# A change to a kernel

A Trainium2 kernel in raw Bass. Each change is traced through the code before it is run; then its result is given, and at the end why.

## The inputs

From the reference program:

~~~python
kernel_name = 'mk_adaln_d1_jaxref_r8_fc2da2'
_drawn_inputs = setup_inputs
def setup_inputs(seed: int=0):
    np.random.seed(seed)
    _w = jnp.asarray
    def _L0_attn_setup():
        import math
        import jax, jax.numpy as jnp
        import numpy as np
        N_HEADS = 16
        LOCAL_HEADS = 8
        GLOBAL_HEADS = N_HEADS - LOCAL_HEADS
        WINDOW = 32
        NEG_INF = -1e+30
        key = jax.random.key(seed)
        ks = jax.random.split(key, 6)
        B, S, E = (1, 512, 128)
        inp = {'hidden_states': jax.random.normal(ks[0], (B, S, E), dtype=jnp.float32), 'Wq': jax.random.normal(ks[1], (E, E), dtype=jnp.float32) * (1.0 / math.sqrt(E)), 'Wk': jax.random.normal(ks[2], (E, E), dtype=jnp.float32) * (1.0 / math.sqrt(E)), 'Wv': jax.random.normal(ks[3], (E, E), dtype=jnp.float32) * (1.0 / math.sqrt(E)), 'Wo': jax.random.normal(ks[4], (E, E), dtype=jnp.float32) * (1.0 / math.sqrt(E)), 'bo': jnp.zeros((E,), dtype=jnp.float32)}
        return inp
    _L0_attn_in = _L0_attn_setup()
    def _L0_ffn_setup():
        import jax, jax.numpy as jnp
        import numpy as np
        E = 16
        H = 128
        F = 256
        TOP_K = 1
        B, S = (2, 128)
        key = jax.random.key(seed)
        ks = jax.random.split(key, 7)
        s = 0.02
        return {'hidden_states': jax.random.normal(ks[0], (B, S, H), jnp.float32), 'w_router': jax.random.normal(ks[1], (E, H), jnp.float32) * s, 'gate_up_proj': jax.random.normal(ks[2], (E, H, 2 * F), jnp.float32) * s, 'down_proj': jax.random.normal(ks[3], (E, F, H), jnp.float32) * s, 'w_gate': jax.random.normal(ks[4], (F, H), jnp.float32) * s, 'w_up': jax.random.normal(ks[5], (F, H), jnp.float32) * s, 'w_down': jax.random.normal(ks[6], (H, F), jnp.float32) * s}
    _L0_ffn_in = _L0_ffn_setup()
    _L0_c = _w((lambda *s: np.random.randn(*s).astype(np.float32) * 0.05)(4, 128))
    _L0_wmod = _w((lambda *s: np.random.randn(*s).astype(np.float32) * 0.05)(128, 6 * 128) * 128 ** (-0.5))
    _d = {'L0_attn_hidden_states': _L0_attn_in['hidden_states'], 'L0_attn_Wq': _L0_attn_in['Wq'], 'L0_attn_Wk': _L0_attn_in['Wk'], 'L0_attn_Wv': _L0_attn_in['Wv'], 'L0_attn_Wo': _L0_attn_in['Wo'], 'L0_attn_bo': _L0_attn_in['bo'], 'L0_ffn_w_router': _L0_ffn_in['w_router'], 'L0_ffn_gate_up_proj': _L0_ffn_in['gate_up_proj'], 'L0_ffn_down_proj': _L0_ffn_in['down_proj'], 'L0_ffn_w_gate': _L0_ffn_in['w_gate'], 'L0_ffn_w_up': _L0_ffn_in['w_up'], 'L0_ffn_w_down': _L0_ffn_in['w_down'], 'L0_c': _L0_c, 'L0_wmod': _L0_wmod}
    _x0 = _d['L0_attn_hidden_states']
    _d['L0_attn_hidden_states'] = jax.random.normal(jax.random.fold_in(jax.random.key(seed), 1), (4, 1024, 128), dtype=_x0.dtype)
    del _x0
    return _d
def setup_inputs(seed=0):
    import zlib
    import numpy as np
    out = dict(_drawn_inputs(seed))
    spreads = {'L0_attn_bo': (0.0, 0.324)}
    factors = {'L0_ffn_w_router': 8.0,
     'L0_ffn_gate_up_proj': 8.0,
     'L0_ffn_down_proj': 8.0,
     'L0_ffn_w_gate': 8.0,
     'L0_ffn_w_up': 8.0,
     'L0_ffn_w_down': 8.0}
    for name, (base, spread) in spreads.items():
        noise = np.random.default_rng([zlib.crc32(name.encode()), seed]).standard_normal(out[name].shape)
        drawn = base * np.exp(spread * noise) if base else spread * noise
        out[name] = jnp.asarray(drawn.astype(out[name].dtype))
    for name, factor in factors.items():
        out[name] = (out[name] * factor).astype(out[name].dtype)
    return out
~~~

## The kernel

This version passes the check below. Parts that the changes do not touch are left out, as marked.

~~~python
from contextlib import ExitStack
import concourse.bass as bass
from concourse import mybir
F32 = mybir.dt.float32
BF16 = mybir.dt.bfloat16
I32 = mybir.dt.int32
ALU = mybir.AluOpType
ACT = mybir.ActivationFunctionType
AX = mybir.AxisListType
P = 128
B, S, E = 4, 1024, 128
TPB = S // P
NT = B * TPB
H, D, WINDOW = 16, 8, 32
SCALE = D ** -0.5
NEG = -1e30
EPS = 1e-5
NE, F = 16, 256
NPART = 3
KS = NPART * NPART * D
KM = KS + NPART
VW = D + 1
UH = 8
# ... lines 24 to 29 stand in the diff
    with ctx:
        def sb(name, shape, dt=F32):
            return ctx.enter_context(nc.sbuf_tensor(name, shape, dt))
        def sem(name):
            return ctx.enter_context(nc.semaphore(name))
        psum = ctx.enter_context(nc.psum_tensor("psum", [P, 8, HALF], F32))
        q_parts_d = nc.dram_tensor("q_parts_d", [H, NPART, D, B * S], BF16, kind="Internal").ap()
        k_parts_d = nc.dram_tensor("k_parts_d", [H, NPART, D, B * S], BF16, kind="Internal").ap()
        v_d = nc.dram_tensor("v_d", [B, P, TPB * H * VW], F32, kind="Internal").ap()
        x_sb = sb("x_sb", [P, NT, E])
        ident = sb("ident", [P, P])
        identb = sb("identb", [P, P], BF16)
        mask_qk = sb("mask_qk", [P, P], BF16)
        mask_kq = sb("mask_kq", [P, P], BF16)
        mask_lq = sb("mask_lq", [P, TPB, 2 * WINDOW], BF16)
        mask_lk = sb("mask_lk", [P, 2, BAND], BF16)
        mod_cols = sb("mod_cols", [P, 4, B])
        mod_rows = sb("mod_rows", [P, B, 4, E])
        attn_sb = sb("attn_sb", [P, NT, E])
        work = sb("work", [P, 29000])
        setup(nc, sem, psum, work, x, x_sb, wqT, wkT, wvT, bo, cT, wmod, ident, identb, mask_qk, mask_kq,
              mask_lq, mask_lk, mod_cols, mod_rows, q_parts_d, k_parts_d, v_d)
        attention(nc, sem, psum, work, attn_sb, ident, identb, mask_qk, mask_kq, mask_lq, mask_lk, q_parts_d,
                  k_parts_d, v_d)
        sorted_d = nc.dram_tensor("sorted_d", [ET * P, E], F32, kind="Internal").ap()
        expert_d = nc.dram_tensor("expert_d", [ET * P, E], F32, kind="Internal").ap()
        feed_forward(nc, sem, psum, work, x_sb, attn_sb, ident, mod_cols, mod_rows, woT, wrT, gate_up, down, wgT,
                     wuT, wdT, sorted_d, expert_d, out)
def setup(nc, sem, psum, work, x, x_sb, wqT, wkT, wvT, bo, cT, wmod, ident, identb, mask_qk, mask_kq,
          mask_lq, mask_lk, mod_cols, mod_rows, q_parts_d, k_parts_d, v_d):
    at = [0]
    def part(n, dt=F32):
        a = work[:, at[0]:at[0] + n]
        at[0] += n
        return a
    wq_sb, wk_sb, wv_sb = part(E), part(E), part(E)
    wmod_sb = part(6 * E)
    bo_sb = part(E)
    c_sb, c_exp, c_silu = part(B), part(B), part(B)
    c_bc = part(B * P).rearrange("p (b m) -> p b m", b=B)
    sign = part(B * E).rearrange("p (b m) -> p b m", b=B)
    size = part(B * E).rearrange("p (b m) -> p b m", b=B)
    stats = part(TPB * 6).rearrange("p (t s) -> p t s", t=TPB)
    mv = part(TPB * 2).rearrange("p (t s) -> p t s", t=TPB)
# ... lines 74 to 76 left out
    xn = part(TPB * E).rearrange("p (t e) -> p t e", t=TPB)
# ... lines 78 to 82 left out
    s_wm, s_w, s_x, s_bo = sem("modulation_weights_in"), sem("projection_weights_in"), sem("x_in"), sem("bo_in")
# ... lines 84 to 89 left out
    s_xT, s_hT, s_modb = sem("x_transposed"), sem("hT_done"), sem("mod_b_copied")
# ... lines 91 to 96 left out
    with nc.Block() as block:
        @block.sync
        def _(sp):
            sp.sem_inc(s_stored, 16)
# ... lines 101 to 105 left out
            with sp.Fori(0, B) as b:
                sp.wait_ge(s_parts, b * 4 + 4)
                cols = bass.ds(b * S, S)
# ... lines 109 to 112 left out
                sp.dma_start(v_d[bass.ds(b, 1)].rearrange("o p n -> (o p) n"),
# ... lines 114 to 116 left out
        def _(pool):
            pool.dma_start(bo_sb, bo.partition_broadcast(P)).then_inc(s_bo, 16)
            pool.memset(ident[:, :], 0.0).then_inc(s_zero, 1)
# ... lines 120 to 126 left out
            for m in (ident, identb):
# ... lines 128 to 134 left out
            for j in range(P // WINDOW):
                rows = mask_lq[j * WINDOW:(j + 1) * WINDOW]
                pool.affine_select(out=rows, in_=rows, compare_op=ALU.is_ge, fill=NEG, base=0,
                                   pattern=[[0, TPB], [1, 2 * WINDOW]], channel_multiplier=-1).then_inc(s_const, 1)
                pool.wait_ge(s_const, 5 + 2 * j)
                pool.affine_select(out=rows, in_=rows, compare_op=ALU.is_ge, fill=NEG, base=WINDOW,
# ... lines 141 to 149 left out
            with pool.Fori(0, B) as b:
# ... lines 151 to 155 left out
            for b in range(B):
                pool.tensor_tensor(size[:, b, :], mod_rows[:, b, 0, :], bo_sb, ALU.mult).then_inc(s_bo_added, 1)
            pool.wait_ge(s_bo_added, B)
            for b in range(B):
                xb = x_sb[:, b * TPB:(b + 1) * TPB, :]
                pool.tensor_tensor(xb, xb, size[:, b, :].unsqueeze(1).broadcast_to([P, TPB, E]),
                                   ALU.add).then_inc(s_bo_added, 1)
        @block.scalar
        def _(act):
            act.sem_inc(s_hT, 2)
            act.sem_inc(s_v, 2)
            act.dma_start(wq_sb, wqT).then_inc(s_w, 16)
            act.dma_start(wk_sb, wkT).then_inc(s_w, 16)
            act.dma_start(wv_sb, wvT).then_inc(s_w, 16)
            act.wait_ge(s_wm, 32)
            act.activation(c_exp, c_sb, ACT.Exp, scale=-1.0).then_inc(s_cexp, 1)
            for b in range(B):
                act.wait_ge(s_rows, b + 1)
                act.activation(mod_rows[:, b], psum[:, b, :].rearrange("p (j e) -> p j e", j=4),
                               ACT.Copy).then_inc(s_rowsb, 1)
            with act.Fori(0, B) as b:
                act.wait_ge(s_modb, b + 1)
                for c in range(2):
# ... lines 179 to 181 left out
                    act.activation(hT[:, c * HALF:(c + 1) * HALF], psum[:, c, :], ACT.Identity,
                                   scale=mod_b[:, 1:2], bias=mod_b[:, 0:1]).then_inc(s_hT, 1)
                for w in range(2):
                    if w == 0:
                        act.wait_ge(s_stored, b * STORES + 16)
                    for c in range(2):
                        act.wait_ge(s_proj, b * 4 + w * 2 + c + 1)
                        act.activation(q_parts[:, w, 0, c * HALF:(c + 1) * HALF], psum[:, 2 + 2 * w + c, :], ACT.Copy,
                                       scale=SCALE if w == 0 else 1.0).then_inc(s_p1, 1)
                for c in range(2):
                    act.wait_ge(s_vproj, b * 2 + c + 3)
                    act.activation(v_sb[:, c * 4:(c + 1) * 4, :, 0:D],
                                   psum[:, 6 + c, :].rearrange("p (t h d) -> p t h d", t=4, h=H),
                                   ACT.Copy).then_inc(s_v, 1)
        @block.vector
        def _(dve):
            dve.sem_inc(s_rest, 4)
# ... lines 199 to 204 left out
            dve.tensor_tensor(c_silu, c_exp, c_sb, ALU.mult).then_inc(s_c, 1)
# ... lines 206 to 215 left out
            for j in (0, 3):
                g = mod_rows[:, :, j, :]
                dve.tensor_scalar(sign, g, 0.0, 2.0, ALU.is_ge, ALU.mult).then_inc(s_mod, 1)
# ... lines 219 to 221 left out
                dve.tensor_tensor(size, g, sign, ALU.mult).then_inc(s_mod, 1)
                dve.wait_ge(s_mod, n + 3)
                n += 3
                dve.scalar_tensor_tensor(out=g, in0=size, scalar=0.25, in1=sign, op0=ALU.max,
                                         op1=ALU.mult).then_inc(s_gate, 1)
                dve.wait_ge(s_gate, 1 if j == 0 else 2)
            with dve.Fori(0, B) as b:
                dve.wait_ge(s_x, B * 16)
                for t in range(TPB):
                    dve.bn_stats(stats[:, t, :], x_sb[:, bass.ds(b * TPB + t, 1), :].rearrange("p o e -> p (o e)")).then_inc(s_stat, 1)
                dve.wait_ge(s_hT, b * 2 + 2)
                dve.wait_ge(s_stat, b * TPB + TPB)
                dve.tensor_copy(mod_b, mod_cols[:, 0:2, bass.ds(b, 1)].rearrange("p j o -> p (j o)")).then_inc(s_modb, 1)
                for t in range(TPB):
                    dve.bn_aggr(mv[:, t, :], stats[:, t, :]).then_inc(s_ln, 1)
                dve.wait_ge(s_ln, b * TPB + TPB)
                dve.tensor_scalar(ve, mv[:, :, 1], EPS, None, ALU.add).then_inc(s_ve, 1)
                dve.wait_ge(s_rstd, b + 1)
                for t in range(TPB):
                    n = dve.tensor_scalar(xn[:, t, :], x_sb[:, bass.ds(b * TPB + t, 1), :].rearrange("p o e -> p (o e)"),
                                          mv[:, t, 0:1], rstd[:, t:t + 1], ALU.subtract, ALU.mult)
                n.then_inc(s_xn, 1)
                for w in range(2):
                    for c in range(2):
# ... lines 246 to 248 left out
                        dve.scalar_tensor_tensor(out=rest[:, w, cols], in0=psum[:, 2 + n, :],
                                                 scalar=SCALE if w == 0 else 1.0, in1=q_parts[:, w, 0, cols],
                                                 op0=ALU.mult, op1=ALU.subtract).then_inc(s_rest, 1)
# ... lines 252 to 257 left out
        def _(pe):
            pe.sem_inc(s_vproj, 2)
            pe.wait_ge(s_wm, 32)
            pe.wait_ge(s_c, 4)
            for n, j in enumerate((0, 1, 3, 4)):
                mm = pe.matmul(psum[:, 4, n * B:(n + 1) * B], wmod_sb[:, j * E:(j + 1) * E], c_silu, start=True, stop=True)
            mm.then_inc(s_cols, 1)
            pe.wait_ge(s_c, 5)
            for b in range(B):
                pe.matmul(psum[:, b, :], c_bc[:, b, :], wmod_sb[:, 2 * E:6 * E], start=True, stop=True).then_inc(s_rows, 1)
            pe.wait_ge(s_const, 1)
            pe.wait_ge(s_w, 48)
            pe.wait_ge(s_rowsb, B)
            pe.wait_ge(s_mod, 1)
            with pe.Fori(0, B) as b:
                pe.wait_ge(s_xn, b + 1)
                for c in range(2):
                    for t in range(4):
                        mm = pe.transpose(psum[:, c, t * P:(t + 1) * P], xn[:, c * 4 + t, :], ident[:, :])
                    mm.then_inc(s_xT, 1)
                for w, wt in enumerate((wq_sb, wk_sb)):
                    for c in range(2):
                        if w == 0:
                            pe.wait_ge(s_hT, b * 2 + c + 3)
# ... lines 282 to 322 left out
        for part in range(parts):
# ... lines 324 to 346 left out
def attention(nc, sem, psum, work, attn_sb, ident, identb, mask_qk, mask_kq, mask_lq, mask_lk, q_parts_d,
              k_parts_d, v_d):
    at = [0]
    def part(n, dt=F32):
        a = work[:, at[0]:at[0] + n]
        at[0] += n
        return a
# ... lines 354 to 382 left out
    def over_slots(eng, slot):
        with eng.Fori(0, B - 1) as b:
# ... lines 385 to 388 left out
    with nc.Block() as block:
        @block.sync
        def _(sp):
            def load(b, u, quad):
                h0, to = 4 * (u + NU * quad), slice(4 * quad, 4 * quad + 4)
                cols = bass.ds(b * S, S)
                def parts(of, i0, i1):
                    return of[h0:h0 + 4, i0:i1, :, cols].rearrange("h i d s -> (i d) h s")
                for r in range(NPART):
                    row = r * NPART * D
                    sp.dma_start(q_rep[u][row:row + NPART * D, to, :], parts(q_parts_d, 0, NPART)).then_inc(s_load[u][quad], 16)
                    cut = row + (NPART - r) * D
                    sp.dma_start(k_rep[u][row:cut, to, :], parts(k_parts_d, r, NPART)).then_inc(s_load[u][quad], 16)
                    if r:
                        sp.dma_start(k_rep[u][cut:row + NPART * D, to, :], parts(k_parts_d, 0, r)).then_inc(s_load[u][quad], 16)
                vals = v_d[bass.ds(b, 1)].rearrange("o p (t h w) -> (o p) t h w", t=TPB, h=H)
                sp.dma_start(v_u[u][:, :, to, :], vals[:, :, h0:h0 + 4, :]).then_inc(s_load[u][quad], 16)
            def rows(u, quad, unit):
# ... lines 407 to 411 left out
            for u in range(NU):
                for quad in (G, L):
                    load(0, u, quad)
            for quad in (G, L):
                rows(0, quad, 0)
            def slot(b, u, s, more):
                if not isinstance(b, int):
                    sp.wait_ge(s_weigh, s * STEPS + TPB + 2)
                    load(b + 1, u, G)
                if more:
                    rows(1 - u, G, s + 1)
                if not isinstance(b, int):
                    sp.wait_ge(s_weigh, s * STEPS + STEPS + 2)
                    load(b + 1, u, L)
                if more:
                    rows(1 - u, L, s + 1)
# ... lines 428 to 431 left out
        def _(pool):
# ... lines 433 to 447 left out
            with pool.Fori(0, B * NU) as unit:
# ... lines 449 to 451 left out
        def _(act):
            act.sem_inc(s_exp, 2)
            act.sem_inc(s_out_free, 1)
            def slot(b, u, s, more):
                n = r = turned = 0
                for step in slot_steps(more):
# ... lines 458 to 481 left out
                    elif step[0] == "out":
                        act.wait_ge(s_weigh, s * STEPS + (step[1] + 1) * TPB + 2)
                        act.wait_ge(s_ring, RING_A + s * RING + turned)
                        act.activation(o_sb, psum[:, 6:8, :].rearrange("p a q -> p (a q)"), ACT.Copy).then_inc(s_out_free, 1)
            over_slots(act, slot)
        @block.vector
        def _(dve):
# ... lines 489 to 491 left out
            dve.sem_inc(s_ring_free, 2)
            def run(step, u, s, n, pair):
                kind = step[0]
                bank = psum[:, 4 + pair]
# ... lines 496 to 507 left out
                elif kind == "turn_m":
# ... lines 509 to 513 left out
                    dve.sem_inc(s_ring_free, 1)
            def after(step, s, n):
# ... lines 516 to 519 left out
                elif step == ("max_l", 3):
                    dve.wait_ge(s_ring_free, n + 3)
                    dve.sem_inc(s_max[L], 1)
# ... lines 523 to 527 left out
            def slot(b, u, s, more):
                n = 0
                for step in slot_steps(more):
# ... lines 531 to 534 left out
                    elif step[0] == "turn_o":
# ... lines 536 to 542 left out
                        dve.tensor_tensor(
                            attn_sb[:, bass.ds(b * TPB + 4 * c, 4), h0 * D:(h0 + 4) * D].rearrange("p t (h d) -> p t h d", h=4),
                            bank[:, :, :, 0:D], inv[c].unsqueeze(3).broadcast_to([P, 4, 4, D]),
                            ALU.mult).then_inc(s_ring_free, 1)
# ... lines 547 to 549 left out
        def _(pe):
            def ring_bank(n, pair):
                pe.wait_ge(s_ring_free, n + 1)
                return psum[:, 4 + pair]
            def run(step, u, batch, unit, n, pair):
# ... lines 555 to 559 left out
                if kind == "turn_m":
                    quad = step[1]
                    pe.wait_ge(s_mparts[quad], unit + 1)
                    bank = ring_bank(n, pair)
# ... lines 564 to 566 left out
                bank = ring_bank(n, pair)
# ... lines 568 to 590 left out
            pe.sem_inc(s_weigh, 2)
# ... lines 592 to 596 left out
            def slot(b, u, s, more):
                n = r = 0
                for step in slot_steps(more):
# ... lines 600 to 648 left out
                                               probs[kb % 2][:, h, q0 - kb * P:q0 - kb * P + w], start=kb == 0,
                                               stop=kb == (3 if half == 0 else 7), skip_group_check=True)
                        mm.then_inc(s_weigh, 1)
                    elif kind == "weigh_l":
                        kt = step[1]
                        pe.wait_ge(s_exp, s * SCORES + 24 + kt + 1 + 2)
                        if kt == 0:
                            pe.wait_ge(s_out_free, s * 2 + 2)
                        end = min(kt * P + BAND, S)
                        for half in range(2):
                            q0, q1 = max(kt * P, half * HALF), min(end, (half + 1) * HALF)
                            if q1 <= q0:
                                continue
                            first = kt == 0 or (half == 1 and kt == 3)
                            for h in range(4):
                                mm = pe.matmul(psum[32 * h:32 * h + VW, 6 + half, q0 - half * HALF:q1 - half * HALF],
                                               v_u[u][:, kt, 4 + h, :], probs[kt % 2][:, h, q0 - kt * P:q1 - kt * P],
                                               start=first, stop=True, skip_group_check=True)
                        mm.then_inc(s_weigh, 1)
                    elif kind == "turn_o":
                        _, quad, c = step
                        pe.wait_ge(s_out_free, s * 2 + quad + 2)
                        bank = ring_bank(RING_A + s * RING + r, r % 2)
                        for t in range(4):
                            mm = pe.transpose(bank[:, t * P:(t + 1) * P], o_sb[:, (4 * c + t) * P:(4 * c + t + 1) * P], ident[:, :])
                        mm.then_inc(s_ring, 1)
                        r += 1
                    elif kind in ("max_g", "max_l", "turn_m"):
                        run(step, 1 - u, b + u, s + 1, RING_A + s * RING + r, r % 2)
                        r += 1
            over_slots(pe, slot)
def feed_forward(nc, sem, psum, work, x_sb, attn_sb, ident, mod_cols, mod_rows, woT, wrT, gate_up, down, wgT,
                 wuT, wdT, sorted_d, expert_d, out):
    at = [0]
    def part(n, dt=F32):
        a = work[:, at[0]:at[0] + n]
        at[0] += n
        return a
# ... lines 687 to 694 stand in the diff
    stats = part(4 * 6).rearrange("p (t s) -> p t s", t=4)
    mv = part(4 * 2).rearrange("p (t s) -> p t s", t=4)
    half_neg, ve, rstd, mod_b = part(4), part(4), part(4), part(2)
    x2 = part(HALF).rearrange("p (t e) -> p t e", t=4)
    h2m, cb_row = part(HALF), part(E)
    logits = part(NT * NE).rearrange("p (t e) -> p t e", t=NT)
    zeros = part(8 * E)
    top, gate_of, best, pos_f, pos = part(NT), part(NT), part(NT), part(NT), part(NT).bitcast(I32)
    pick = part(NT * NE).rearrange("p (t e) -> p t e", t=NT)
    pick_b = part(NT * NE // 2).bitcast(BF16).rearrange("p (t e) -> p t e", t=NT)
    lower = part(NE)
    steps_of = part(NT)
    tri16 = part(NE * NE).rearrange("p (e f) -> p e f", e=NE)
    before = part(P // 2).bitcast(BF16)
    ones = part(P // 2).bitcast(BF16)
    slots = part(ET)
    count, tiles, ends, starts = part(NE), part(NE), part(NE), part(NE)
# ... lines 712 to 733 stand in the diff
    s_stage, s_aT, s_attnT, s_y = sem("attn_staged"), sem("attn_turned"), sem("attnT_ready"), sem("attn_projected")
    s_gated, s_x2 = sem("attn_gated"), sem("x2_ready")
    s_stat, s_aggr, s_ve, s_rstd, s_xn = (sem("stats2_done"), sem("aggr2_done"), sem("ve2_done"), sem("rstd2_done"),
                                          sem("xn2_done"))
    s_modb = sem("mod2_copied")
    s_xT, s_h2T, s_h2m, s_h2 = sem("xn2_turned"), sem("h2T_ready"), sem("h2_scaled"), sem("h2_ready")
    s_log, s_logs = sem("logits_summed"), sem("logits_copied")
    s_gate, s_up, s_silu, s_act = sem("gate_ready"), sem("up_ready"), sem("silu_ready"), sem("act_ready")
    s_dn, s_dng, s_x3 = sem("shared_ready"), sem("shared_gated"), sem("x3_ready")
    with nc.Block() as block:
        @block.sync
        def _(sp):
            sp.dma_start(wo_sb, woT).then_inc(s_w, 16)
            sp.dma_start(wr_sb, wrT).then_inc(s_w, 16)
# ... lines 748 to 761 stand in the diff
            pool.memset(zeros, 0.0).then_inc(s_zero, 1)
            pool.memset(half_neg, -0.5).then_inc(s_zero, 1)
            pool.wait_ge(s_zero, 2)
            with pool.Fori(0, B) as b:
                for c in range(2):
                    n = b * 2 + c
                    pool.wait_ge(s_ve, n + 1)
                    pool.tensor_tensor(rstd, ve, half_neg, ALU.pow).then_inc(s_rstd, 1)
                    pool.wait_ge(s_xn, n + 1)
                    pool.tensor_tensor(h2m.rearrange("p (t e) -> p t e", t=4), xn.rearrange("p (t e) -> p t e", t=4),
                                       cb_row.unsqueeze(1).broadcast_to([P, 4, E]), ALU.mult).then_inc(s_h2m, 1)
        @block.scalar
        def _(act):
            act.sem_inc(s_h2T, 1)
            with act.Fori(0, B) as b:
                for c in range(2):
                    n = b * 2 + c
                    act.activation(stage.rearrange("p (t e) -> p t e", t=4), attn_sb[:, bass.ds(b * TPB + 4 * c, 4), :],
                                   ACT.Copy).then_inc(s_stage, 1)
                    act.wait_ge(s_aT, n + 1)
                    act.activation(attnT, psum[:, 0, :], ACT.Copy).then_inc(s_attnT, 1)
                    act.wait_ge(s_xT, n + 1)
                    act.wait_ge(s_modb, b * 2 + 1)
                    act.activation(h2T, psum[:, 2, :], ACT.Identity, scale=mod_b[:, 1:2], bias=mod_b[:, 0:1])\
                        .then_inc(s_h2T, 1)
                    act.wait_ge(s_gate, n + 1)
                    act.wait_ge(s_act, n + 1)
                    act.activation(silu, psum[:, 4:6, :], ACT.Silu).then_inc(s_silu, 1)
        @block.vector
        def _(dve):
            dve.sem_inc(s_act, 1)
            dve.sem_inc(s_dng, 1)
            with dve.Fori(0, B) as b:
                for c in range(2):
                    n = b * 2 + c
                    x4 = x_sb[:, bass.ds(b * TPB + 4 * c, 4), :]
                    tmp4 = tmp.rearrange("p (t e) -> p t e", t=4)
                    def row(j):
                        return mod_rows[:, bass.ds(b, 1), j, :].broadcast_to([P, 4, E])
                    if c == 0:
                        dve.wait_ge(s_h2T, n + 1)
                        dve.tensor_copy(mod_b, mod_cols[:, 2:4, bass.ds(b, 1)].rearrange("p j o -> p (j o)")).then_inc(s_modb, 1)
                        dve.tensor_copy(cb_row, mod_rows[:, bass.ds(b, 1), 2, :].rearrange("p o e -> p (o e)")).then_inc(s_modb, 1)
                    dve.wait_ge(s_y, n + 1)
                    dve.tensor_tensor(tmp4, psum[:, 1, :].rearrange("p (t e) -> p t e", t=4), row(0), ALU.mult).then_inc(s_gated, 1)
# ... lines 807 to 809 left out
                    for t in range(4):
                        dve.bn_stats(stats[:, t, :], x2[:, t, :]).then_inc(s_stat, 1)
                    dve.wait_ge(s_stat, n * 4 + 4)
                    dve.tensor_copy(ve, stats[:, :, 0]).then_inc(s_aggr, 1)
                    for t in range(4):
                        dve.bn_aggr(mv[:, t, :], stats[:, t, :]).then_inc(s_aggr, 1)
                    dve.wait_ge(s_aggr, n * 5 + 5)
                    dve.tensor_scalar(ve, mv[:, :, 1], EPS, None, ALU.add).then_inc(s_ve, 1)
                    dve.wait_ge(s_rstd, n + 1)
                    for t in range(4):
                        st = dve.tensor_scalar(xn[:, t * E:(t + 1) * E],
                                               x2[:, t, :], mv[:, t, 0:1], rstd[:, t:t + 1], ALU.subtract, ALU.mult)
                    st.then_inc(s_xn, 1)
                    dve.wait_ge(s_h2m, n + 1)
                    dve.tensor_tensor(attn_sb[:, bass.ds(b * TPB + 4 * c, 4), :], h2m.rearrange("p (t e) -> p t e", t=4),
                                      row(1), ALU.add).then_inc(s_h2, 1)
                    dve.wait_ge(s_log, n + 1)
                    dve.tensor_copy(logits[:, bass.ds(b * TPB + 4 * c, 4), :],
                                    psum[:, 3, 0:4 * NE].rearrange("p (t e) -> p t e", t=4)).then_inc(s_logs, 1)
                    dve.wait_ge(s_up, n + 1)
                    dve.wait_ge(s_silu, n + 1)
                    dve.tensor_tensor(act_s, psum[:, 6:8, :], silu, ALU.mult).then_inc(s_act, 1)
                    dve.wait_ge(s_dn, n + 1)
                    dve.tensor_tensor(tmp4, psum[:, 0, :].rearrange("p (t e) -> p t e", t=4), row(3), ALU.mult).then_inc(s_dng, 1)
# ... lines 834 to 837 left out
        def _(pe):
            pe.wait_ge(s_w, 80)
            with pe.Fori(0, B) as b:
                for c in range(2):
# ... lines 842 to 845 left out
                    for t in range(4):
                        mm = pe.transpose(psum[:, 0, tile[t]], stage[:, tile[t]], ident[:, :])
                    mm.then_inc(s_aT, 1)
                    pe.wait_ge(s_attnT, n + 1)
                    for t in range(4):
                        mm = pe.matmul(psum[:, 1, tile[t]], attnT[:, tile[t]], wo_sb, start=True, stop=True)
                    mm.then_inc(s_y, 1)
                    pe.wait_ge(s_xn, n + 1)
                    for t in range(4):
                        mm = pe.transpose(psum[:, 2, tile[t]], xn[:, tile[t]], ident[:, :])
                    mm.then_inc(s_xT, 1)
                    pe.wait_ge(s_h2T, n + 2)
                    for t in range(4):
                        mm = pe.matmul(psum[:, 3, t * NE:(t + 1) * NE], h2T[:, tile[t]], wr_sb, start=True, stop=True)
                    mm.then_inc(s_log, 1)
                    for f in range(2):
                        mm = pe.matmul(psum[:, 4 + f, :], wg_sb[:, f * P:(f + 1) * P], h2T, start=True, stop=True)
                    mm.then_inc(s_gate, 1)
                    for f in range(2):
                        mm = pe.matmul(psum[:, 6 + f, :], wu_sb[:, f * P:(f + 1) * P], h2T, start=True, stop=True)
                    mm.then_inc(s_up, 1)
                    pe.wait_ge(s_act, n + 2)
                    for t in range(4):
                        for f in range(2):
                            mm = pe.matmul(psum[:, 0, tile[t]], act_s[:, f, tile[t]], wd_sb[:, f, :], start=f == 0, stop=f == 1)
                    mm.then_inc(s_dn, 1)
def route(nc, sem, psum, attn_sb, sorted_d, logits, top, gate_of, best, pos_f, pos, pick, pick_b, lower, steps_of,
          tri16, before, ones, slots, count, tiles, ends, starts, cmp, expert_f, expert):
# ... lines 874 to 877 left out
    with nc.Block() as block:
        @block.gpsimd
        def _(pool):
            small = dict(allow_small_or_imprecise_dtypes=True)
            pool.iota(lower, pattern=[[-1, NE]], base=NE, channel_multiplier=0, **small).then_inc(s_c, 1)
            pool.iota(steps_of, pattern=[[P, NT]], base=0, channel_multiplier=0, **small).then_inc(s_c, 1)
            pool.iota(slots, pattern=[[1, ET]], base=0, channel_multiplier=0, **small).then_inc(s_c, 1)
# ... lines 885 to 888 left out
            pool.affine_select(out=tri16, in_=tri16, compare_op=ALU.is_ge, fill=0.0, base=0,
                               pattern=[[1, NE], [-1, NE]], channel_multiplier=0).then_inc(s_c, 1)
# ... lines 891 to 893 left out
            for t in range(NT):
                if t % TPB == 0:
                    pool.wait_ge(s_scaled, t // TPB + 1)
                pool.indirect_dma_start(sorted_d[:, :], bass.IndirectOffsetOnAxis(ap=pos[:, t:t + 1], axis=0),
# ... lines 898 to 904 left out
        def _(dve):
# ... lines 906 to 910 left out
            shape = [P, NT, NE]
# ... lines 912 to 915 left out
            then(dve.tensor_tensor(pick, pick, lower.unsqueeze(1).broadcast_to(shape), ALU.mult))
# ... lines 917 to 920 left out
            dve.wait_ge(s_sig, 1)
            for b in range(B):
                rows = attn_sb[:, b * TPB:(b + 1) * TPB, :]
                dve.tensor_tensor(rows, rows, gate_of[:, b * TPB:(b + 1) * TPB].unsqueeze(2).broadcast_to([P, TPB, E]),
                                  ALU.mult).then_inc(s_scaled, 1)
            dve.wait_ge(s_counts, 1)
            then(dve.tensor_reduce(count, psum[:, 1, :].rearrange("p (t e) -> p e t", t=NT), AX.X, ALU.add))
            cmp_n = cmp[:, 0:NE * NT].rearrange("p (e n) -> p e n", e=NE)
            then(dve.tensor_tensor(cmp_n, count.unsqueeze(2).broadcast_to([P, NE, NT]),
                                   steps_of.unsqueeze(1).broadcast_to([P, NE, NT]), ALU.is_gt))
            then(dve.tensor_reduce(tiles, cmp_n, AX.X, ALU.add))
            cmp_e = cmp[:, 0:NE * NE].rearrange("p (e f) -> p e f", e=NE)
            then(dve.tensor_tensor(cmp_e, tri16, tiles.unsqueeze(1).broadcast_to([P, NE, NE]), ALU.mult))
            then(dve.tensor_reduce(ends, cmp_e, AX.X, ALU.add))
            then(dve.tensor_tensor(starts, ends, tiles, ALU.subtract))
            then(dve.tensor_scalar(starts, starts, float(P), None, ALU.mult))
            dve.wait_ge(s_places, 1)
            placed = cmp[:, 0:NT * NE].rearrange("p (t e) -> p t e", t=NT)
            then(dve.tensor_tensor(placed, psum[:, 0, :].rearrange("p (t e) -> p t e", t=NT),
                                   starts.unsqueeze(1).broadcast_to(shape), ALU.add))
            then(dve.tensor_tensor(placed, placed, pick, ALU.mult))
            then(dve.tensor_reduce(pos_f, placed, AX.X, ALU.add))
            dve.tensor_copy(pos, pos_f).then_inc(s_pos, 1)
            cmp_s = cmp.rearrange("p (s e) -> p s e", s=ET)
            then(dve.tensor_tensor(cmp_s, slots.unsqueeze(2).broadcast_to([P, ET, NE]),
                                   ends.unsqueeze(1).broadcast_to([P, ET, NE]), ALU.is_ge))
            then(dve.tensor_reduce(expert_f, cmp_s, AX.X, ALU.add))
            then(dve.tensor_scalar(expert_f, expert_f, float(NE - 1), None, ALU.min))
            then(dve.tensor_copy(expert, expert_f))
        @block.tensor
        def _(pe):
            pe.wait_ge(s_c, 8)
            pe.wait_ge(s_pick, 1)
            flat = pick_b.rearrange("p t e -> p (t e)")
            pe.matmul(psum[:, 1, :], ones, flat, start=True, stop=True).then_inc(s_counts, 1)
            pe.matmul(psum[:, 0, :], before, flat, start=True, stop=False)
            for t in range(NT - 1):
# ... lines 958 to 1078 stand in the diff
    with nc.Block() as block:
        @block.gpsimd
        def _(pool):
            for t in range(NT):
                pool.indirect_dma_start(attn_sb[:, t, :], None, expert_d[:, :],
                                        bass.IndirectOffsetOnAxis(ap=pos[:, t:t + 1], axis=0)).then_inc(s_got, 16)
                if t % 4 == 3:
                    pool.wait_ge(s_got, 16 * (t + 1))
        @block.vector
        def _(dve):
            for g in range(NT // 4):
                y = attn_sb[:, 4 * g:4 * g + 4, :]
                x4 = x_sb[:, 4 * g:4 * g + 4, :]
                dve.wait_ge(s_got, 64 * (g + 1))
                dve.tensor_tensor(y, y, mod_rows[:, g // 2:g // 2 + 1, 3, :].broadcast_to([P, 4, E]), ALU.mult).then_inc(s_gated, 1)
                dve.wait_ge(s_gated, g + 1)
                dve.tensor_tensor(x4, x4, y, ALU.add).then_inc(s_sum, 1)
        @block.sync
        def _(sp):
            for g in range(NT // 4):
                sp.wait_ge(s_sum, g + 1)
                sp.dma_start(out_v[:, 4 * g:4 * g + 4, :], x_sb[:, 4 * g:4 * g + 4, :]).then_inc(s_out, 16)
            sp.wait_ge(s_out, 16 * (NT // 4))
def kernel(L0_attn_hidden_states, L0_attn_Wq, L0_attn_Wk, L0_attn_Wv, L0_attn_Wo, L0_attn_bo, L0_ffn_w_router,
           L0_ffn_gate_up_proj, L0_ffn_down_proj, L0_ffn_w_gate, L0_ffn_w_up, L0_ffn_w_down, L0_c, L0_wmod):
    import numpy as np
    import concourse.bacc as bacc
    from concourse import mybir as mb
    from concourse.bass_utils import run_bass_kernel_spmd as run
    given = [
        ("x", L0_attn_hidden_states), ("wqT", np.transpose(L0_attn_Wq)), ("wkT", np.transpose(L0_attn_Wk)),
        ("wvT", np.transpose(L0_attn_Wv)), ("woT", np.transpose(L0_attn_Wo)), ("bo", L0_attn_bo),
        ("wrT", np.transpose(L0_ffn_w_router)), ("gate_up", L0_ffn_gate_up_proj), ("down", L0_ffn_down_proj),
        ("wgT", np.transpose(L0_ffn_w_gate)), ("wuT", np.transpose(L0_ffn_w_up)), ("wdT", np.transpose(L0_ffn_w_down)),
        ("cT", np.transpose(L0_c)), ("wmod", L0_wmod),
    ]
    nc = bacc.Bacc("TRN2", target_bir_lowering=False, num_devices=1)
    arrays, args = {}, []
# ... lines 1117 to 1120 left out
    out = nc.dram_tensor("out_dram", (B, S, E), F32, kind="ExternalOutput").ap()
# ... lines 1122 to 1124 left out
~~~

## The check

Each version is built for the chip and then run in the instruction-level simulator with its race detector on. The run must end, and the outputs must be finite and agree with the reference within bounds. A version can fail by a data race, a semaphore race, a deadlock, NaN or inf, wrong values, a read of memory that it has not written, or a refusal by the build. The simulator fills memory that was never written with NaN and refuses most reads of bytes that still belong to an earlier tile. The race detector takes semaphore waits and drains, with what follows from them, as order. Queue order serves between TensorE's matmuls and transposes, except in the row-tile case below; on another engine it does not order a compute instruction's write after an earlier compute instruction's read, whatever the distance. It also counts as data races, when nothing orders them, two engines on one PSUM bank and 32-partition quadrant, reads included; two matmuls from different row tiles of one tiling mode into one bank and quadrant; and two Pool instructions in which different Q7 cores both read or both write the same 16 partitions, the cores being counted from each operand's start partition. A wait on an engine's compute instruction covers its earlier compute instructions. Most reads of SBUF or PSUM bytes last written under another tensor's name are refused, padding included.

## Change 1, to the kernel above

~~~diff
--- before.py
+++ after.py
@@ -24,6 +24,7 @@
 NU = 2
 BAND = P + WINDOW
 ET = NT + NE
+WE = 2 * F + 2 * E
 HALF = 512
 def adaln_kernel(nc, x, wqT, wkT, wvT, woT, bo, wrT, gate_up, down, wgT, wuT, wdT, cT, wmod, out):
     ctx = ExitStack()
@@ -687,8 +688,7 @@
     wo_sb, wr_sb = part(E), part(NE)
     wg_sb, wu_sb = part(F), part(F)
     wd_sb = part(2 * E).rearrange("p (c e) -> p c e", c=2)
-    gu_sb = part(NE * 2 * F)
-    dn_sb = part(NE * 2 * E)
+    w_all = part(NE * WE)
     stage, attnT, xn, h2T, tmp = part(HALF), part(HALF), part(HALF), part(HALF), part(HALF)
     silu = part(2 * HALF).rearrange("p (c s) -> p c s", c=2)
     act_s = part(2 * HALF).rearrange("p (c s) -> p c s", c=2)
@@ -712,22 +712,21 @@
     cmp = part(ET * NE)
     expert_f = part(ET)
     expert = part(ET).bitcast(I32)
-    h_in = [part(P) for _ in range(2)]
+    h_in = [part(P) for _ in range(4)]
     h_inT = [part(P) for _ in range(2)]
-    w_gu = [part(2 * F) for _ in range(2)]
-    w_dn = [part(2 * E) for _ in range(2)]
+    w_tile = [part(WE) for _ in range(2)]
     silu_e = [part(2 * P) for _ in range(2)]
     act_e = [part(2 * P) for _ in range(2)]
     y_out = [part(P) for _ in range(2)]
     dense(nc, sem, psum, x_sb, attn_sb, ident, mod_cols, mod_rows, woT, wrT, gate_up, down, wgT, wuT, wdT, sorted_d,
-          wo_sb, wr_sb, wg_sb, wu_sb, wd_sb, gu_sb, dn_sb, stage, attnT, xn, h2T, tmp, silu, act_s, stats, mv,
+          wo_sb, wr_sb, wg_sb, wu_sb, wd_sb, w_all, stage, attnT, xn, h2T, tmp, silu, act_s, stats, mv,
           half_neg, ve, rstd, mod_b, logits, zeros, x2, h2m, cb_row)
     route(nc, sem, psum, attn_sb, sorted_d, logits, top, gate_of, best, pos_f, pos, pick, pick_b, lower, steps_of,
           tri16, before, ones, slots, count, tiles, ends, starts, cmp, expert_f, expert)
-    experts(nc, sem, psum, ident, sorted_d, expert_d, gu_sb, dn_sb, expert, h_in, h_inT, w_gu, w_dn, silu_e, act_e, y_out)
+    experts(nc, sem, psum, ident, sorted_d, expert_d, w_all, expert, h_in, h_inT, w_tile, silu_e, act_e, y_out)
     combine(nc, sem, x_sb, attn_sb, mod_rows, pos, expert_d, out)
 def dense(nc, sem, psum, x_sb, attn_sb, ident, mod_cols, mod_rows, woT, wrT, gate_up, down, wgT, wuT, wdT, sorted_d,
-          wo_sb, wr_sb, wg_sb, wu_sb, wd_sb, gu_sb, dn_sb, stage, attnT, xn, h2T, tmp, silu, act_s, stats, mv,
+          wo_sb, wr_sb, wg_sb, wu_sb, wd_sb, w_all, stage, attnT, xn, h2T, tmp, silu, act_s, stats, mv,
           half_neg, ve, rstd, mod_b, logits, zeros, x2, h2m, cb_row):
     s_w, s_ew = sem("dense_weights_in"), sem("expert_weights_in")
     s_zero, s_zeroed = sem("dense_zeros_made"), sem("sorted_rows_zeroed")
@@ -748,14 +747,16 @@
             sp.dma_start(wg_sb, wgT).then_inc(s_w, 16)
             sp.dma_start(wu_sb, wuT).then_inc(s_w, 16)
             sp.dma_start(wd_sb, wdT.rearrange("(c p) e -> p c e", p=P)).then_inc(s_w, 16)
-            sp.dma_start(gu_sb.rearrange("p (e f) -> p e f", e=NE), gate_up.rearrange("e h f -> h e f")).then_inc(s_ew, 16)
-            sp.dma_start(dn_sb.rearrange("p (e c h) -> p e c h", e=NE, c=2),
-                         down.rearrange("e (c p) h -> p e c h", p=P)).then_inc(s_ew, 16)
+            w_e = w_all.rearrange("p (e w) -> p e w", e=NE)
+            sp.dma_start(w_e[:, :, 0:2 * F], gate_up.rearrange("e h f -> h e f")).then_inc(s_ew, 16)
+            for f in range(2):
+                sp.dma_start(w_e[:, :, 2 * F + f * E:2 * F + (f + 1) * E],
+                             down[:, f * P:(f + 1) * P, :].rearrange("e p h -> p e h")).then_inc(s_ew, 16)
             sp.wait_ge(s_zero, 2)
             for n in range(ET // 8):
                 sp.dma_start(sorted_d[n * 8 * P:(n + 1) * 8 * P, :].rearrange("(p r) e -> p (r e)", p=P),
                              zeros).then_inc(s_zeroed, 16)
-            sp.wait_ge(s_ew, 32)
+            sp.wait_ge(s_ew, 48)
             sp.wait_ge(s_zeroed, 16 * (ET // 8))
         @block.gpsimd
         def _(pool):
@@ -958,121 +959,125 @@
                 mm = pe.matmul(psum[:, 0, (t + 1) * NE:], ones, pick_b[:, t:t + 1, :].broadcast_to([P, NT - 1 - t, NE]),
                                start=False, stop=t == NT - 2)
             mm.then_inc(s_places, 1)
-def experts(nc, sem, psum, ident, sorted_d, expert_d, gu_sb, dn_sb, expert, h_in, h_inT, w_gu, w_dn, silu_e, act_e, y_out):
-    s_in = [sem("even_rows_in"), sem("odd_rows_in")]
-    s_turn, s_hT = sem("rows_turned"), sem("rowsT_ready")
-    s_wgu, s_wdn = sem("gate_up_copied"), sem("down_copied")
+def experts(nc, sem, psum, ident, sorted_d, expert_d, w_all, expert, h_in, h_inT, w_tile, silu_e, act_e, y_out):
+    s_in = [sem(f"rows{i}_in") for i in range(4)]
+    s_turn, s_hT, s_w = sem("rows_turned"), sem("rowsT_ready"), sem("expert_weights_copied")
     s_gu, s_silu, s_act = sem("expert_gate_up_ready"), sem("expert_silu_ready"), sem("expert_act_ready")
-    s_y, s_yout, s_st = sem("expert_rows_ready"), sem("expert_rows_copied"), sem("expert_rows_stored")
+    s_y, s_yout = sem("expert_rows_ready"), sem("expert_rows_copied")
+    s_st = [sem("even_expert_rows_stored"), sem("odd_expert_rows_stored")]
+    LOOPS = ET // 4 - 1
     with nc.Block() as block:
         @block.sync
         def _(sp):
-            sp.sem_inc(s_st, 16)
-            def load(n, p):
-                sp.wait_ge(s_turn, n + 1)
-                sp.dma_start(h_in[p], sorted_d[bass.ds(n * P, P), :]).then_inc(s_in[p], 16)
-            def store(n, p):
-                sp.wait_ge(s_yout, n + 3)
-                sp.dma_start(expert_d[bass.ds(n * P, P), :], y_out[p]).then_inc(s_st, 16)
-            load(0, 0)
-            load(1, 1)
-            with sp.Fori(0, ET // 2 - 1) as i:
-                for p in range(2):
-                    load(i * 2 + p + 2, p)
-                    store(i * 2 + p, p)
-            store(ET - 2, 0)
-            store(ET - 1, 1)
-            sp.wait_ge(s_st, 16 * ET + 16)
+            def load(n, q):
+                sp.dma_start(h_in[q], sorted_d[bass.ds(n * P, P), :]).then_inc(s_in[q], 16)
+            for q in range(4):
+                load(q, q)
+            with sp.Fori(0, LOOPS) as i:
+                for q in range(4):
+                    sp.wait_ge(s_turn, i * 4 + q + 1)
+                    load(i * 4 + q + 4, q)
         @block.scalar
         def _(act):
-            act.sem_inc(s_wdn, 1)
-            act.sem_inc(s_yout, 2)
-            def copy_weights(n, p):
-                e = act.value_load(expert[0:1, bass.ds(n, 1)], min_val=0, max_val=NE - 1)
-                act.wait_ge(s_y, n + 1)
-                act.activation(w_dn[p], dn_sb[:, bass.ds(e * 2 * E, 2 * E)], ACT.Copy).then_inc(s_wdn, 1)
-            def turn(n, p):
-                act.wait_ge(s_turn, n + 3)
+            for st in s_st:
+                act.sem_inc(st, 16)
+            def turn(n, q):
+                act.wait_ge(s_turn, n + 1)
                 act.wait_ge(s_gu, n + 1)
-                act.activation(h_inT[p], psum[:, p, 0:P], ACT.Copy).then_inc(s_hT, 1)
-            def silu(n, p):
+                act.activation(h_inT[q % 2], psum[:, q % 2, 0:P], ACT.Copy).then_inc(s_hT, 1)
+            def silu(n, q):
                 act.wait_ge(s_gu, n + 3)
                 act.wait_ge(s_act, n + 1)
-                act.activation(silu_e[p], psum[:, 2 + p, 0:2 * P], ACT.Silu).then_inc(s_silu, 1)
-            def copy_out(n, p):
+                act.activation(silu_e[q % 2], psum[:, 2 + q % 2, 0:2 * P], ACT.Silu).then_inc(s_silu, 1)
+            def copy_out(n, q, pair):
                 act.wait_ge(s_y, n + 3)
-                act.wait_ge(s_st, n * 16 + 16)
-                act.activation(y_out[p], psum[:, 4 + p, 0:P], ACT.Copy).then_inc(s_yout, 1)
+                act.wait_ge(s_st[q % 2], pair * 16 + 16)
+                act.activation(y_out[q % 2], psum[:, 4 + q % 2, 0:P], ACT.Copy).then_inc(s_yout, 1)
+            def store(n, q):
+                act.wait_ge(s_yout, n + 3)
+                act.dma_start(expert_d[bass.ds(n * P, P), :], y_out[q % 2]).then_inc(s_st[q % 2], 16)
+            act.sem_inc(s_yout, 2)
             turn(0, 0)
             turn(1, 1)
-            copy_weights(0, 0)
             silu(0, 0)
-            with act.Fori(0, ET // 2 - 1) as i:
-                for p in range(2):
-                    n = i * 2 + p
-                    turn(n + 2, p)
-                    copy_weights(n + 1, 1 - p)
-                    silu(n + 1, 1 - p)
-                    copy_out(n, p)
-            copy_weights(ET - 1, 1)
-            silu(ET - 1, 1)
-            copy_out(ET - 2, 0)
-            copy_out(ET - 1, 1)
+            with act.Fori(0, LOOPS) as i:
+                for q in range(4):
+                    n = i * 4 + q
+                    turn(n + 2, q + 2)
+                    copy_out(n, q, i * 2 + q // 2)
+                    silu(n + 1, q + 1)
+                    store(n, q)
+            for q in range(4):
+                n = ET - 4 + q
+                if q < 2:
+                    turn(n + 2, q + 2)
+                copy_out(n, q, n // 2)
+                if q < 3:
+                    silu(n + 1, q + 1)
+                store(n, q)
+            for st in s_st:
+                act.wait_ge(st, 8 * ET + 16)
         @block.vector
         def _(dve):
             dve.sem_inc(s_act, 2)
-            def copy_weights(n, p):
+            def copy_weights(n, q):
                 e = dve.value_load(expert[0:1, bass.ds(n, 1)], min_val=0, max_val=NE - 1)
-                dve.wait_ge(s_gu, n + 1)
-                dve.tensor_copy(w_gu[p], gu_sb[:, bass.ds(e * 2 * F, 2 * F)]).then_inc(s_wgu, 1)
-            def mult(n, p):
+                dve.wait_ge(s_y, n + 1)
+                dve.tensor_copy(w_tile[q % 2], w_all[:, bass.ds(e * WE, WE)]).then_inc(s_w, 1)
+            def mult(n, q):
                 dve.wait_ge(s_silu, n + 1)
                 dve.wait_ge(s_y, n + 1)
-                dve.tensor_tensor(act_e[p], psum[:, 2 + p, 2 * P:4 * P], silu_e[p], ALU.mult).then_inc(s_act, 1)
+                dve.tensor_tensor(act_e[q % 2], psum[:, 2 + q % 2, 2 * P:4 * P], silu_e[q % 2], ALU.mult).then_inc(s_act, 1)
             copy_weights(0, 0)
             copy_weights(1, 1)
             mult(0, 0)
-            with dve.Fori(0, ET // 2 - 1) as i:
-                for p in range(2):
-                    n = i * 2 + p
-                    copy_weights(n + 2, p)
-                    mult(n + 1, 1 - p)
-            mult(ET - 1, 1)
+            with dve.Fori(0, LOOPS) as i:
+                for q in range(4):
+                    n = i * 4 + q
+                    mult(n + 1, q + 1)
+                    copy_weights(n + 2, q + 2)
+            for q in range(3):
+                mult(ET - 3 + q, q + 1)
+                if q < 2:
+                    copy_weights(ET - 2 + q, q + 2)
         @block.tensor
         def _(pe):
             pe.sem_inc(s_gu, 2)
             pe.sem_inc(s_y, 2)
-            pe.sem_inc(s_turn, 2)
-            def turn(n, p):
-                pe.wait_ge(s_in[p], (n - p) * 8 + 16)
-                pe.transpose(psum[:, p, 0:P], h_in[p], ident[:, :]).then_inc(s_turn, 1)
-            def gate_up(n, p):
+            def turn(n, q, turns):
+                pe.wait_ge(s_in[q % 4], turns * 16 + 16)
+                pe.transpose(psum[:, q % 2, 0:P], h_in[q % 4], ident[:, :]).then_inc(s_turn, 1)
+            def gate_up(n, q):
                 pe.wait_ge(s_hT, n + 1)
-                pe.wait_ge(s_wgu, n + 1)
+                pe.wait_ge(s_w, n + 1)
                 pe.wait_ge(s_act, n + 1)
                 for f in range(4):
-                    mm = pe.matmul(psum[:, 2 + p, f * P:(f + 1) * P], w_gu[p][:, f * P:(f + 1) * P], h_inT[p], start=True, stop=True)
+                    mm = pe.matmul(psum[:, 2 + q % 2, f * P:(f + 1) * P], w_tile[q % 2][:, f * P:(f + 1) * P], h_inT[q % 2],
+                                   start=True, stop=True)
                 mm.then_inc(s_gu, 1)
-            def down(n, p):
+            def down(n, q):
                 pe.wait_ge(s_act, n + 3)
-                pe.wait_ge(s_wdn, n + 2)
                 pe.wait_ge(s_yout, n + 1)
                 for f in range(2):
-                    mm = pe.matmul(psum[:, 4 + p, 0:P], act_e[p][:, f * P:(f + 1) * P], w_dn[p][:, f * P:(f + 1) * P],
-                                   start=f == 0, stop=f == 1)
+                    mm = pe.matmul(psum[:, 4 + q % 2, 0:P], act_e[q % 2][:, f * P:(f + 1) * P],
+                                   w_tile[q % 2][:, 2 * F + f * E:2 * F + (f + 1) * E], start=f == 0, stop=f == 1)
                 mm.then_inc(s_y, 1)
-            turn(0, 0)
-            turn(1, 1)
+            turn(0, 0, 0)
+            turn(1, 1, 0)
             gate_up(0, 0)
-            with pe.Fori(0, ET // 2 - 1) as i:
-                for p in range(2):
-                    n = i * 2 + p
-                    turn(n + 2, p)
-                    gate_up(n + 1, 1 - p)
-                    down(n, p)
-            gate_up(ET - 1, 1)
-            down(ET - 2, 0)
-            down(ET - 1, 1)
+            with pe.Fori(0, LOOPS) as i:
+                for q in range(4):
+                    n = i * 4 + q
+                    turn(n + 2, q + 2, i + (q + 2) // 4)
+                    gate_up(n + 1, q + 1)
+                    down(n, q)
+            for q in range(4):
+                n = ET - 4 + q
+                if q < 2:
+                    turn(n + 2, q + 2, LOOPS)
+                if q < 3:
+                    gate_up(n + 1, q + 1)
+                down(n, q)
 def combine(nc, sem, x_sb, attn_sb, mod_rows, pos, expert_d, out):
     s_got, s_gated, s_sum, s_out = sem("expert_rows_back"), sem("expert_rows_gated"), sem("result_ready"), sem("result_out")
     out_v = out.rearrange("b (t p) e -> p (b t) e", p=P)
~~~

### Trace

**Step 1. The diff, in order.**
- `WE = 2 * F + 2 * E` = 768, a new constant.
- `gu_sb` and `dn_sb` become one `w_all`. `h_in` grows from 2 buffers to 4, and `w_gu`/`w_dn` become `w_tile` (two of 768).
- Signatures of `dense` and `experts` follow.
- In `dense`, three weight DMAs go into `w_all`, and `s_ew` is waited at 48.
- `experts`, semaphores: four `s_in`, one `s_w`, two `s_st`; `s_turn` loses its head start of 2. `LOOPS` = 48/4 − 1 = 11.
- `experts`, sync: loads only, four deep.
- `experts`, scalar: stores move here and the weight copy leaves.
- `experts`, vector: one copy per tile, after `mult`.
- `experts`, tensor: loops unrolled by 4. PSUM banks 0–5 as before.

**Step 2. Space.** `w_all` is 16·768 = 12288, equal to the old 8192 + 4096. `w_tile` is 1536, equal to 1024 + 512. Only `h_in` grows, by 256 floats. Adding up the `part` calls: 13200 through `w_all`, 20542 through `zeros`, 22878 through `expert`, then 512 + 256 + 1536 + 512 + 512 + 256 gives 26462, against 29000 in `work`. It fits.

**Step 3. Is the expert layout right?** `w_e[:, :, 0:2 * F]` is [128, 16, 512], matching `gate_up` as h e f. For each `f`, `w_e[:, :, 2*F+f*E:...]` is [128, 16, 128], matching `down[:, f*P:(f+1)*P, :]` as p e h. Together they fill all 768 columns of each expert. Three DMAs give 48, the value now waited. The largest read is 15·768 + 768 = 12288, the end of the buffer. `down` multiplies columns `2*F+f*E`, the block whose contraction rows are `f*P` onward, against `act_e[:, f*P:...]`. Values agree.

**Step 4. Loads and `h_in`.** Tile m goes to slot m%4. The loop loads `i*4+q+4`, ending at 10·4 + 3 + 4 = 47. Could a load overwrite rows still being transposed? It waits `s_turn >= i*4+q+1`; with no head start that means tile 4i+q has finished its transpose. `turn` waits `turns*16+16` with turns = `i + (q+2)//4`: tile 2 gives slot 2, 16; tile 4 (i=0, q=2) gives slot 0, 32; tile 45 (i=10, q=3) gives slot 1, turns 11, 192; tiles 46 and 47 use `LOOPS` = 11. Each equals 16·(m//4 + 1). A slot has one DMA in flight, so increments cannot mix. The removed sync end-wait is not needed for loads, since the tensor queue waits for every one.

**Step 5. Transpose bank and `h_inT`.** `turn(n+2)` rewrites bank n%2. Its old reader is the scalar copy of tile n, and the preceding `gate_up(n)` waited `s_hT >= n+1`, which covers it. The scalar copy of m rewrites `h_inT[m%2]` after `s_gu >= m+1`; with the start of 2, that is `gate_up(m-2)` done. Its own data needs `s_turn >= m+1`, consistent with the removed head start. The other scalar copy possibly running is on the opposite bank.

**Step 6. `w_tile`.** Gate-up and down now share one buffer, so does the release cover both readers? `copy_weights(m)` waits `s_y >= m+1`, start 2, so `down(m-2)` is done. `gate_up(m-2)` precedes it on the tensor queue, and the Trainium skill's TensorE page states that matmuls complete in program order. Both reads are therefore covered. `gate_up(m)` waits `s_w >= m+1`, the copy of m; `down(m)` needs no further wait because it follows `gate_up(m)`. Removal of `s_wdn` loses nothing.

**Step 7. Banks 2–5, `silu_e`, `act_e`.** `gate_up(m)` waits `s_act >= m+1`, start 2: `mult(m-2)` done, itself after `silu(m-2)`. `silu(m)` waits `s_gu >= m+3`, the right product, and `s_act >= m+1` for its buffer. `mult(m)` waits `s_silu >= m+1`, so scalar and vector never read one bank together, and `s_y >= m+1` for `act_e`. `down(m)` waits `s_act >= m+3` and `s_yout >= m+1`, meaning `copy_out(m-2)` has left the bank. All hold for parity `q%2`, since 4i, 44 and 45−1 are even.

**Step 8. Stores.** `copy_out` waits `pair*16+16`. Tile 0: 16, from the scalar queue's own `sem_inc`. Tile 2 (i=0, q=2): pair 1, 32, after store 0. Tile 43: pair 10·2+1 = 21. Epilogue 44..47: pairs 22, 22, 23, 23. Is the activation finished when the same engine issues the DMA? `act.wait_ge(s_yout, n + 3)` requires 2 + n + 1 increments, so yes. Each parity has one store in flight. The last wait is 8·48 + 16 = 400 = 16 + 24·16, so `combine` reads finished rows after this block.

**Step 9. Can the new order block?** First trip n=0: the scalar queue does `turn(2)`, `copy_out(0)`, `silu(1)`, `store(0)`. `copy_out(0)` needs `down(0)`, which sits behind `turn(2)` and `gate_up(1)`; those need load 2, the prologue `turn(1)` and `copy_weights(1)`. `down(0)` needs `mult(0)`, from the prologue `silu(0)`. Then `silu(1)` has `gate_up(1)`, `mult(1)` follows, and `copy_weights(2)` needs only `down(0)`. A middle trip n=20: `gate_up(21)` needs `copy_weights(21)`, issued on trip 19 after `mult(20)`; `mult(20)` needs `silu(20)`, which follows `copy_out(19)`, which needs `down(19)` of the previous trip. Each edge goes to an earlier trip or an earlier place, so no cycle.

**Step 10. Last trips.** Loop ends: turns to 45, gate-ups to 44, downs to 43, mults to 44, copies to 45. Epilogue adds turns 46–47, gate-ups 45–47, downs 44–47, mults 45–47, copies 46–47, silus 45–47. `gate_up(47)` waits for `s_w` 48: `copy_weights(47)` needs `s_y` 48, the value after `down(45)`, one tensor step earlier. Counts close.

**Step 11. Legality.** The scalar queue may issue DMAs, and does so in `setup`. The vector copy is SBUF to SBUF. `value_load` bounds keep the slice in range; there are eight printed calls on vector rather than four, a small growth. Semaphores rise by two in this phase. Registers used by the builder are not visible; nothing printed suggests exhaustion.

**Step 12. Forecast.** No fault emerges. The riskiest new access is `copy_weights` overwriting `w_tile`, now read by two matmul groups; `dve.wait_ge(s_y, n + 1)` closes it. The version is expected to pass.

Verdict before the run: it passes the check (chance of passing: 90 in 100).

### Result

The version passed the check.

## Why change 1 passed

A near version failed with a semaphore race:

~~~text
SemaphoreRace: Activation (I-5481) waits for semaphore $206 expert_rows_stored >= 48, which can be met by Activation (I-5446) (incremented it to 48) and also by Activation (I-5471) (incremented it to 64): on hardware the wait may pass after either.
~~~

From that version to this one:

~~~diff
--- before.py
+++ after.py
@@ -964,5 +964,6 @@
     s_turn, s_hT, s_w = sem("rows_turned"), sem("rowsT_ready"), sem("expert_weights_copied")
     s_gu, s_silu, s_act = sem("expert_gate_up_ready"), sem("expert_silu_ready"), sem("expert_act_ready")
-    s_y, s_yout, s_st = sem("expert_rows_ready"), sem("expert_rows_copied"), sem("expert_rows_stored")
+    s_y, s_yout = sem("expert_rows_ready"), sem("expert_rows_copied")
+    s_st = [sem("even_expert_rows_stored"), sem("odd_expert_rows_stored")]
     LOOPS = ET // 4 - 1
     with nc.Block() as block:
@@ -979,5 +980,6 @@
         @block.scalar
         def _(act):
-            act.sem_inc(s_st, 32)
+            for st in s_st:
+                act.sem_inc(st, 16)
             def turn(n, q):
                 act.wait_ge(s_turn, n + 1)
@@ -988,11 +990,11 @@
                 act.wait_ge(s_act, n + 1)
                 act.activation(silu_e[q % 2], psum[:, 2 + q % 2, 0:2 * P], ACT.Silu).then_inc(s_silu, 1)
-            def copy_out(n, q):
+            def copy_out(n, q, pair):
                 act.wait_ge(s_y, n + 3)
-                act.wait_ge(s_st, n * 16 + 16)
+                act.wait_ge(s_st[q % 2], pair * 16 + 16)
                 act.activation(y_out[q % 2], psum[:, 4 + q % 2, 0:P], ACT.Copy).then_inc(s_yout, 1)
             def store(n, q):
                 act.wait_ge(s_yout, n + 3)
-                act.dma_start(expert_d[bass.ds(n * P, P), :], y_out[q % 2]).then_inc(s_st, 16)
+                act.dma_start(expert_d[bass.ds(n * P, P), :], y_out[q % 2]).then_inc(s_st[q % 2], 16)
             act.sem_inc(s_yout, 2)
             turn(0, 0)
@@ -1003,5 +1005,5 @@
                     n = i * 4 + q
                     turn(n + 2, q + 2)
-                    copy_out(n, q)
+                    copy_out(n, q, i * 2 + q // 2)
                     silu(n + 1, q + 1)
                     store(n, q)
@@ -1010,9 +1012,10 @@
                 if q < 2:
                     turn(n + 2, q + 2)
-                copy_out(n, q)
+                copy_out(n, q, n // 2)
                 if q < 3:
                     silu(n + 1, q + 1)
                 store(n, q)
-            act.wait_ge(s_st, 16 * ET + 32)
+            for st in s_st:
+                act.wait_ge(st, 8 * ET + 16)
         @block.vector
         def _(dve):
~~~

The easiest place to break was the reuse of `y_out[q % 2]`. `copy_out` may overwrite that buffer only after the store of two tiles earlier has landed, and two stores can be in flight at once.

The near version had one `s_st`, started at 32, with `act.wait_ge(s_st, n * 16 + 16)`. For tile 2 the wait is 48. `store(0)` raises the count from 32 to 48 and `store(1)` to 64, and both are issued before `copy_out(2)`. The message names exactly this: 48, met by the increment to 48 and also by the one to 64; the two instructions are likely those two stores. The rule comes from the message and from the Trainium skill's DMA page, which gives each in-flight slot its own semaphore.

Here `act.wait_ge(s_st[q % 2], pair * 16 + 16)` uses one semaphore per buffer. For tile 2 it asks 32 of the even one: 16 at the start plus `store(0)`. `store(2)` comes after `copy_out(2)`, so each semaphore has at most one store pending and only one increment can meet the wait.

The kernel before the change used one `s_st` safely: it started at 16, so `copy_out(1)` needed 32, the completion of `store(0)`, and stores never overlapped.

The trace in hindsight. The forecast was right. Step 8 decided it: it traces the pairs 0, 1, 21, 22 and 23, finds "Each parity has one store in flight", and reaches the final 400, all of which recount. Step 12 ranked `w_tile` as the riskiest access; the near run shows that the store semaphores were a place that did break, and step 8 had closed it. The space total of 26462 and the turn count of 192 recount too. The pass settles, for the build, the register doubt of step 11, which rested on code that is not printed, and for the simulator the cycle question of step 9. A chip run is not run.

To carry over. When stores from alternating buffers may overlap, check that each wait for a buffer's release counts a semaphore on which no DMA outside the wait's count can be pending before the counted ones have landed. Raising the starting value of a shared semaphore can let a later store meet the earlier store's wait.
